# A change to a kernel

A Trainium2 kernel in raw Bass. Each change is traced through the code before it is run; then its result is given, and at the end why.

## The inputs

The reference program's inputs, by name, type and shape:

~~~text
L0_attn_hidden_states: float32 [2, 512, 512]
L0_attn_in_proj_w: float32 [18560, 512]
L0_attn_conv_w: float32 [10240, 1, 4]
L0_attn_conv_b: float32 [10240]
L0_attn_dt_bias: float32 [128]
L0_attn_D: float32 [128]
L0_attn_norm_w: float32 [8192]
L0_attn_out_proj_w: float32 [512, 8192]
L0_ffn_w1: float32 [1376, 512]
L0_ffn_w3: float32 [1376, 512]
L0_ffn_w2: float32 [512, 1376]
L0_ffn_lora_A1: float32 [16, 512]
L0_ffn_lora_B1: float32 [1376, 16]
L0_ffn_lora_A3: float32 [16, 512]
L0_ffn_lora_B3: float32 [1376, 16]
L0_ffn_lora_A2: float32 [16, 1376]
L0_ffn_lora_B2: float32 [512, 16]
~~~

## The kernel

This version passes the check below. Parts that the changes do not touch are left out, as marked.

~~~python
import concourse.bass as bass
from concourse import mybir
from contextlib import ExitStack
P = 128
BATCH, SEQ, DM = 2, 512, 512
CHUNK = 128
NC = SEQ // CHUNK
KT = DM // P
NH, HD, NS, NG = 128, 64, 128, 8
INTER = NH * HD
GH = NH // NG
GC = GH * HD
CT = GC // P
NBLK = CT + 2
BLK_B, BLK_C = CT, CT + 1
# ... lines 16 to 18 left out
QUADS = GH // 4
# ... lines 20 to 24 left out
W_X, W_GATE, W_OUT = NBLK, 2 * KT, CT
# ... lines 26 to 30 left out
BATCH_SLICES = 1 + NG * UNIT_SLICES + FFN_SLICES
RAW = 4
STEP_BLOCKS = [[0, 1, 2], [3, 4, 5], [6, 7], [BLK_B, BLK_C]]
AHEAD = 3
XW_SLOT = [0, 1, 2, 0, 1, 2, 0, 1, 2, 1]
def slot_before(k):
    return max(j for j in range(-NBLK, k) if XW_SLOT[j] == XW_SLOT[k])
class Unit:
    def __init__(self, c, a=0, i=None):
        self.c, self.a, self.i = c, a, i
    def back(self, n=1):
        return Unit(self.c - n, self.a, self.i)
    def value(self, per_unit, k):
        if self.i is None:
            return per_unit * self.c + k
        return self.i * (per_unit * self.a) + (per_unit * self.c + k)
    @property
    def parity(self):
        return self.c % 2
def wait(eng, sem, value):
    if isinstance(value, int) and value <= 0:
        return
    eng.wait_ge(sem, value)
def build(nc, x_in, w_stream, dt_w, f_stream, params, head_rows, const_f, const_seg, out):
# ... lines 55 to 57 left out
    with ctx:
# ... lines 59 to 65 left out
        gw_h = sb("gw_h", [P, W_GATE, 512], f32r)
        gw_l = sb("gw_l", [P, W_GATE, 512], f32r)
        wo_h = sb("wo_h", [P, W_OUT, 512], f32r)
        wo_l = sb("wo_l", [P, W_OUT, 512], f32r)
# ... lines 70 to 77 left out
        dts = sb("dts", [P, 4 * NC + 1, NH])
        gs = sb("gs", [P, 2, 4 * NC + 1, GH])
        cpar = sb("cpar", [P, 2, NBLK * 5])
        nw = sb("nw", [P, 2, CT])
        cs_r = sb("cs_r", [P, 2, QUADS, 512], bf16)
        cs_l = sb("cs_l", [P, 2, QUADS, P], bf16)
# ... lines 84 to 87 left out
        pm = sb("pm", [P, QUADS, 4, CHUNK])
# ... lines 89 to 112 left out
        s_xhi, s_fhi, s_slice, s_turn = sem("s_xhi"), sem("s_fhi"), sem("s_slice"), sem("s_turn")
# ... lines 114 to 118 left out
        s_gs, s_exp, s_tap0, s_yhi = sem("s_gs"), sem("s_exp"), sem("s_tap0"), sem("s_yhi")
        s_silu, s_sg, s_xev, s_sq = sem("s_silu"), sem("s_sg"), sem("s_xev"), sem("s_sq")
# ... lines 121 to 136 left out
        N_SEG, N_TAP = NC * QUADS, NBLK * (TAPS - 1)
        N_XEV = NBLK - 1
# ... lines 139 to 142 left out
        def rings():
            xp, m = [], []
            for c in range(NC):
                xp += [("conv", k) for k in STEP_BLOCKS[c]] + [("gate", (c, 0)), ("gate", (c, 1))]
# ... lines 147 to 149 left out
                m += [("x", k) for k in STEP_BLOCKS[c] if k != BLK_C]
                m += [("st", (c, 0)), ("st", (c, 1))] if c + 1 < NC else []
            assert len(xp) % 2 == 0 and len(m) % 2 == 0
            return {what: n % 2 for n, what in enumerate(xp)}, {what: n % 2 for n, what in enumerate(m)}
        XP_BANK, M_BANK = rings()
        xp_bank = lambda kind, k: XP_BANK[kind, k]
# ... lines 156 to 169 stand in the diff
                for c in range(NC):
                    for kind, off, k in step_slices(c, ga < NG, ga > 0):
                        index[kind, ga + off, k] = n
                        n += 1
            assert n == 1 + NG * UNIT_SLICES
            return index
        INDEX = stream_index()
        def place(b, kind, unit, k):
            def at(g):
                if kind == "x" and k < AHEAD and g == 0:
                    return k if b == 0 else AHEAD + (b - 1) * BATCH_SLICES + INDEX["x", NG, k]
                return AHEAD + b * BATCH_SLICES + INDEX[kind, g, k]
            g = unit.c - b * NG
            if unit.i is None:
                return Unit(at(g))
            a1, a2, a3 = (at(g + unit.a * i) for i in (1, 2, 3))
            assert a3 - a2 == a2 - a1
            return Unit(a1 - (a2 - a1), a2 - a1, unit.i)
        def dt_place(b):
            return Unit(AHEAD + b * BATCH_SLICES)
        def ffn_place(b, k, o=None):
            base = AHEAD + 1 + b * BATCH_SLICES + NG * UNIT_SLICES
# ... lines 192 to 201 stand in the diff
                enter(i)
                for r in range(2):
                    for c in range(NC):
                        step(b, c, Unit(first + r, 2, i), Unit(first + r - 1, 2, i))
# ... lines 206 to 211 stand in the diff
            if c:
                return ub, c - 1
            return None if ub.i is None and ub.c == b * NG else (ub.back(), NC - 1)
        def turn(at):
            return Unit(at.c // RAW, at.a // RAW, at.i)
        def hidden_tiles(eng, b, step):
            for o in range(OT % 2 + 2):
                step(b, Unit(o))
            with eng.Fori(1, OT // 2) as i:
                for r in range(2):
                    step(b, Unit(OT % 2 + r, 2, i))
        def of_batch(b, o):
            return Unit(b * OT + o.c, o.a, o.i)
# ... lines 225 to 233 left out
        def _(sp):
            sp.dma_start(cf[:], const_f.rearrange("n p l -> p n l")).then_inc(s_const, 16)
            for n in range(3):
                sp.dma_start(pm[:, n, :, :], const_seg[n].rearrange("p (a l) -> p a l", a=4)).then_inc(s_const, 16)
            sp.dma_start(dts[:, R_D, :], head_rows[2:3, :].to_broadcast([P, NH])).then_inc(s_const, 16)
            def load_raw(at, src):
                wait(sp, s_slice, at.value(1, 1 - RAW))
                sp.dma_start(raw[:, at.c % RAW, :], src).then_inc(s_raw[at.c % RAW], 16)
            def group(b, unit):
                return Unit(unit.c - b * NG, unit.a, unit.i)
            def load_slice(b, kind, unit, k):
                row = {"x": 0, "gate": W_X, "out": W_X + W_GATE}[kind] + k
                load_raw(place(b, kind, unit, k), w_stream[group(b, unit).value(UNIT_SLICES, row)])
            def load_conv_par(b, unit):
                wait(sp, s_tap, unit.value(N_TAP, -N_TAP))
                sp.dma_start(cpar[:, unit.parity, :], params[group(b, unit).value(1, 0)][:, 0:NBLK * 5]).then_inc(s_par[unit.parity], 16)
            def load_norm_w(b, unit):
                wait(sp, s_omm, unit.value(NC, -NC))
                sp.dma_start(nw[:, unit.parity, :], params[group(b, unit).value(1, 0)][:, NBLK * 5:]).then_inc(s_nw[unit.parity], 16)
            def load_cs(b, unit, c):
                wait(sp, s_seg, unit.value(N_SEG, (c - 1) * QUADS))
                d, h0 = c % 2, group(b, unit).value(GH, 0)
                sp.dma_start(cs_r[0:3, d, :, :].rearrange("p q n -> p (q n)"),
                             css[b, :, c, bass.ds(h0, GH), :].rearrange("p h l -> p (h l)")).then_inc(s_cs[d], 16)
                for p in range(3):
                    sp.dma_start(cs_l[3 + 4 * p:7 + 4 * p, d, :, :],
                                 css[b, p, c, bass.ds(h0, GH), :].rearrange("(q j) l -> j q l", j=4)).then_inc(s_cs[d], 16)
            def step(b, c, ua, ub):
                if ub is not None and c + 1 < NC:
                    load_cs(b, ub, c + 1)
                if ua is not None and c + 1 == NC:
                    load_cs(b, ua, 0)
                    load_conv_par(b, Unit(ua.c + 1, ua.a, ua.i))
                if ua is not None and c == 1:
                    load_norm_w(b, ua)
                base = ua if ua is not None else Unit(ub.c + 1, ub.a, ub.i)
                for kind, off, k in step_slices(c, ua is not None, ub is not None):
                    load_slice(b, kind, Unit(base.c + off, base.a, base.i), k)
            def load_x(b):
                for j in range(NC):
                    sp.dma_start(xtok[:, 0, j, 0:DM], x_in[b, j * P:(j + 1) * P, :]).then_inc(s_xin, 16)
            for b in range(BATCH):
                wait(sp, s_ln, 4 * NC * b)
                load_x(b)
                for n in range(2):
                    sp.dma_start(yacc[:, n * NH:(n + 1) * NH], head_rows[n:n + 1, :].to_broadcast([P, NH])).then_inc(s_xin, 16)
                if b == 0:
                    for k in range(AHEAD):
                        load_slice(b, "x", Unit(0), k)
                    load_conv_par(b, Unit(0))
                load_raw(dt_place(b), dt_w)
                for p in range(3):
                    wait(sp, s_dtc, N_DTC * b + 6 + 2 * p)
# ... lines 287 to 293 stand in the diff
                def hidden(b, o):
                    for k in range(TILE_SLICES):
                        load_raw(ffn_place(b, k, o), f_stream[o.value(TILE_SLICES, 1 + k)])
                hidden_tiles(sp, b, hidden)
                load_raw(ffn_place(b, FFN_SLICES - 1), f_stream[FFN_SLICES - 1])
                for j in range(NC):
                    wait(sp, s_ln, NC * (4 * b + 3) + j + 1)
                    sp.dma_start(out[b, j * P:(j + 1) * P, :], acc[:, j, :]).then_inc(s_out, 16)
            sp.wait_ge(s_out, BATCH * N_OUT_DMA)
            sp.wait_ge(s_par[0], 16 * (BATCH * NG // 2 + 1))
        @block.gpsimd
        def _(pool):
# ... lines 306 to 313 left out
            def low(at, hi, lo, s_high, count):
                wait(pool, s_high, count)
                pool.tensor_tensor(lo, raw[:, at.c % RAW, :], hi.bitcast(fp32), ALU.subtract).then_inc(s_slice, 1)
            def split_slice(b, kind, unit, k):
                at = place(b, kind, unit, k)
                if kind == "x":
                    wait(pool, s_xblk, unit.value(NBLK, slot_before(k) + 1))
                    split(at, xw_h[:, XW_SLOT[k], :], xw_l[:, XW_SLOT[k], :], s_xhi, unit.value(NBLK, k + 1))
                elif kind == "gate":
                    low(at, gw_h[:, k, :], gw_l[:, k, :], s_ghi, unit.value(W_GATE, k + 1))
                else:
                    if k == 0:
                        scale(b, unit, 0)
                    if k + 1 < W_OUT:
                        scale(b, unit, k + 1)
                    low(at, wo_h[:, k, :], wo_l[:, k, :], s_ohi, unit.value(W_OUT, k + 1))
            def scale(b, unit, k):
                at = place(b, "out", unit, k)
                if k == 0:
                    wait(pool, s_nw[unit.parity], Unit(unit.c // 2, unit.a // 2, unit.i).value(16, 16))
                wait(pool, s_raw[at.c % RAW], turn(at).value(16, 16))
                src = raw[:, at.c % RAW, :]
                pool.tensor_tensor(src, src, nw[:, unit.parity, k:k + 1].to_broadcast([P, 512]), ALU.mult).then_inc(s_scaled, 1)
# ... lines 337 to 345 left out
            def decayed(u, c):
                wait(pool, s_xdt, u.value(NC, c + 1))
                wait(pool, s_smm, u.value(2 * (NC - 1), 2 * c))
                pool.tensor_tensor(by_head(xdec[:]), by_head(xdt[:]), heads(gs[:, u.parity, R_DEC + c, :]),
                                   ALU.mult).then_inc(s_xdec, 1)
            def step(b, c, ua, ub):
                lag = lagging(b, c, ub)
                if lag:
                    rstd(*lag)
                if ub is not None and c + 1 < NC:
                    decayed(ub, c)
                base = ua if ua is not None else Unit(ub.c + 1, ub.a, ub.i)
                for kind, off, k in step_slices(c, ua is not None, ub is not None):
                    split_slice(b, kind, Unit(base.c + off, base.a, base.i), k)
# ... lines 360 to 366 left out
            for b in range(BATCH):
                wait(pool, s_out, N_OUT_DMA * b)
                pool.memset(acc[:], 0.0).then_inc(s_zero, 1)
                if b == 0:
                    for k in range(AHEAD):
                        split_slice(b, "x", Unit(0), k)
# ... lines 373 to 379 stand in the diff
                wait(pool, s_omm, (b + 1) * NG * NC)
                split(ffn_place(b, 0), gw_h[:, 4, :], gw_l[:, 4, :], s_fhi, N_FHI * b + 2)
                def hidden(b, o):
# ... lines 383 to 393 left out
        def _(act):
            def conv_first_tap(u, k, n):
                d = u.parity
                wait(act, s_xblk, u.value(NBLK, k + 1))
                if k == 0:
                    wait(act, s_par[d], Unit(u.c // 2, u.a // 2, u.i).value(16, 16))
                free_conv_slot(act, u, k, n)
                act.activation(conv[:, n, :], XP[xp_bank("conv", k)][:], ACT.Identity, bias=cpar[:, d, 5 * k + 4:5 * k + 5],
                               scale=cpar[:, d, 5 * k + 3:5 * k + 4]).then_inc(s_tap0, 1)
            def free_conv_slot(eng, u, k, n):
                c = step_of(k)
                prev = [kk for kk in STEP_BLOCKS[c - 1][n:n + 1] if kk < CT] if c else []
                if prev:
                    wait(eng, s_xtr, u.value(N_XEV, prev[0] + 1))
                elif c == 0 and n < 2:
                    wait(eng, s_silu, u.value(NBLK, -(2 - n) + 1))
                elif c == 0:
                    wait(eng, s_xtr, u.value(N_XEV, STEP_BLOCKS[1][2] + 1 - N_XEV))
            def conv_silu(u, k, n):
                wait(act, s_tap, u.value(N_TAP, 3 * k + 3))
                if k < CT:
                    dst = conv[:, n, :]
                elif k == BLK_B:
                    wait(act, s_cbm, u.value(1, 0))
                    wait(act, s_xtr, u.value(N_XEV, 0))
                    dst = b_ch[:]
                else:
                    dst = c_ch[:, u.parity, :]
                act.activation(dst, conv[:, n, :], ACT.Silu).then_inc(s_silu, 1)
            def keep_tokens(u, k):
                wait(act, s_xtr, u.value(N_XEV, k + 1))
                src = MB[m_bank("x", k)][:]
                if k < CT:
                    if k == 0:
                        wait(act, s_yin, u.value(NC, -NC))
                    act.copy(xtok[:, u.parity, :, k * P:(k + 1) * P], src.rearrange("p (c n) -> p c n", c=NC)).then_inc(s_xev, 1)
                else:
                    wait(act, s_smm, u.value(2 * (NC - 1), 0))
                    act.copy(b_tok[:], src).then_inc(s_xev, 1)
            def decay(u, c, q):
                wait(act, s_seg, u.value(N_SEG, c * QUADS + q + 1))
                wait(act, s_ymm, u.value(2 * NC, 2 * (c - 1) + q // 2 + 1))
                act.activation(pm[:, q, :, :], SG[q % 2][:].rearrange("p (j l) -> p j l", j=4), ACT.Exp).then_inc(s_exp, 1)
            def gate(u, c, h):
                wait(act, s_gmm, u.value(2 * NC, 2 * c + h + 1))
                wait(act, s_yg, u.value(2 * NC, 2 * (c - 1) + h + 1))
                wait(act, s_sq, u.value(2 * NC, 2 * (c - 1) + h + 1))
                act.activation(sg[:, h * HALF:(h + 1) * HALF], XP[xp_bank("gate", (c, h))][:], ACT.Silu).then_inc(s_sg, 1)
            def y_high(u, c, h):
                wait(act, s_ytr, u.value(2 * NC, 2 * c + h + 1))
                wait(act, s_omm, u.value(NC, c))
                act.copy(yT_h[:, 4 * h:4 * h + 4, :], MB[m_bank("y", (c, h))][:].rearrange("p (k n) -> p k n", k=4)).then_inc(s_yhi, 1)
            def squares(u, c, h):
                wait(act, s_yg, u.value(2 * NC, 2 * c + h + 1))
                wait(act, s_rst, u.value(3 * NC, 3 * (c - 1) + 1))
                act.activation(sg[:, h * HALF:(h + 1) * HALF], yacc[:, h * HALF:(h + 1) * HALF], ACT.Square, accum_out=ssq[:, h:h + 1]).then_inc(s_sq, 1)
            def weights_high(at, dst, s_high):
                wait(act, s_raw[at.c % RAW], turn(at).value(16, 16))
                act.copy(dst, raw[:, at.c % RAW, :]).then_inc(s_high, 1)
            def out_high(b, u, k):
                if k == 0:
                    wait(act, s_omm, u.value(NC, 0))
                wait(act, s_scaled, u.value(W_OUT, k + 1))
                act.copy(wo_h[:, k, :], raw[:, place(b, "out", u, k).c % RAW, :]).then_inc(s_ohi, 1)
            def gate_high(b, u, k):
# ... lines 459 to 471 stand in the diff
                    conv_first_tap(ua, k, n)
                if lag:
                    y_high(*lag, 0)
                    y_high(*lag, 1)
                for n, k in enumerate(blocks[1:2]):
                    conv_first_tap(ua, k, n + 1)
# ... lines 478 to 505 stand in the diff
                    act.copy(xT_h[:, kt, :], bank[kt][:]).then_inc(s_trh, 1)
            for b in range(BATCH):
                input_high(2 * b)
# ... lines 509 to 511 left out
                act.activation(xdec[:, 512:1024], xdec[:, 0:512], ACT.Ln, bias=1.0).then_inc(s_sp, 1)
                for n, row in enumerate((R_E, R_DEC, R_CD)):
                    wait(act, s_csm, 4 * b + n + 1)
                    act.activation(dts[:, row:row + NC, :], bank[5 + n][:].rearrange("p (c h) -> p c h", c=NC), ACT.Exp).then_inc(s_dexp, 1)
# ... lines 516 to 522 stand in the diff
                wait(act, f_low, b + 1)
                act.activation(wo_h[:, 2, :], bank[3][:], ACT.Copy, scale=2.0).then_inc(f_lowh, 1)
                def tile_high(b, o):
                    wait(act, f_down, of_batch(b, o).value(1, -1))
                    for n, slot in enumerate((4 + o.c % 2, o.c % 2)):
                        weights_high(ffn_place(b, 2 + n, o), wo_h[:, slot, :], s_whi)
                def hidden(b, o):
# ... lines 530 to 536 left out
                    act.copy(yT_h[:, 4 * d:4 * d + 4, :].rearrange("p a n -> p (a n)"), sg[:, 512:1024]).then_inc(f_hi, 1)
# ... lines 538 to 541 left out
        def _(dve):
            def conv_taps(u, k, n):
                d = u.parity
                src = XP[xp_bank("conv", k)]
                for tap in range(TAPS - 1):
                    sh = tap + 1
                    if tap == 0:
                        wait(dve, s_tap0, u.value(NBLK, k + 1))
                    else:
                        wait(dve, s_tap, u.value(N_TAP, 3 * k + tap))
                    w = 5 * k + (TAPS - 1 - sh)
                    dve.scalar_tensor_tensor(conv[:, n, sh:], src[:, 0:SEQ - sh], cpar[:, d, w:w + 1], conv[:, n, sh:],
                                             op0=ALU.mult, op1=ALU.add).then_inc(s_tap, 1)
            def with_dt(u, c):
                if c == 0:
                    wait(dve, s_xev, u.value(N_XEV, N_XEV))
                    wait(dve, s_gs, u.value(1, 1))
                wait(dve, s_ymm, u.value(2 * NC, 2 * c))
                wait(dve, s_xdec, u.value(NC - 1, min(c, NC - 1)))
                dve.tensor_tensor(by_head(xdt[:]), by_head(xtok[:, u.parity, c, :]), heads(gs[:, u.parity, R_DT + c, :]),
                                  ALU.mult).then_inc(s_xdt, 1)
            def with_d(u, c):
                wait(dve, s_ytr, u.value(2 * NC, 2 * c))
                wait(dve, s_sq, u.value(2 * NC, 2 * c))
                dve.tensor_tensor(by_head(yacc[:]), by_head(xtok[:, u.parity, c, :]), heads(gs[:, u.parity, R_D, :]),
# ... lines 567 to 572 left out
            def scores(u, c, q):
                wait(dve, s_exp, u.value(N_SEG, c * QUADS + q + 1))
                if c == 0 and q == 0:
                    wait(dve, s_cb, u.value(1, 1))
                dve.tensor_tensor(pm[:, q, :, :], pm[:, q, :, :], cb[:, c:c + 1, :].to_broadcast([P, 4, CHUNK]),
                                  ALU.mult).then_inc(s_pm, 1)
# ... lines 579 to 583 left out
            def y_half(u, c, h):
                half = slice(h * HALF, (h + 1) * HALF)
                hs = slice(h * HH, (h + 1) * HH)
                wait(dve, s_ymm, u.value(2 * NC, 2 * c + h + 1))
                wait(dve, s_yin, u.value(NC, c + 1))
                dve.tensor_tensor(yacc[:, half], YD[:], yacc[:, half], ALU.add).then_inc(s_ych, 1)
                if c:
                    dve.tensor_tensor(by_head(ytmp[:]), by_head(YO[:]), heads(gs[:, u.parity, R_E + c, hs]),
                                      ALU.mult).then_inc(s_ych, 1)
                    wait(dve, s_ych, u.value(N_YCH, n_ych(c, h, 1) + 1))
                    dve.tensor_tensor(yacc[:, half], yacc[:, half], ytmp[:], ALU.add).then_inc(s_ych, 1)
                    wait(dve, s_ych, u.value(N_YCH, n_ych(c, h, 2) + 1))
                else:
                    wait(dve, s_ych, u.value(N_YCH, n_ych(c, h, 0) + 1))
                wait(dve, s_sg, u.value(2 * NC, 2 * c + h + 1))
                dve.tensor_tensor(yacc[:, half], yacc[:, half], sg[:, half], ALU.mult).then_inc(s_yg, 1)
            def state(u, c):
                at = 0 if c == 0 else 2 + 3 * (c - 1)
                wait(dve, s_ymm, u.value(2 * NC, 2 * c + 2))
                if c:
                    dve.tensor_tensor(by_head(st[:]), by_head(st[:]), heads(gs[:, u.parity, R_CD + c, :]),
                                      ALU.mult).then_inc(s_st, 1)
                    wait(dve, s_st, u.value(N_ST, at + 1))
                for h in range(2):
                    half = slice(h * HALF, (h + 1) * HALF)
                    wait(dve, s_smm, u.value(2 * (NC - 1), 2 * c + h + 1))
                    src = MB[m_bank("st", (c, h))]
                    if c:
# ... lines 612 to 617 stand in the diff
                if ub is not None:
                    if c == 0:
                        wait(dve, s_cbm, ub.value(1, 1))
                        dve.tensor_copy(cb[:], MB[m_bank("cb", 0)][:].rearrange("p (c l) -> p c l", c=NC)).then_inc(s_cb, 1)
# ... lines 622 to 639 stand in the diff
                y_half(ub, c, 1)
                if c + 1 < NC:
                    state(ub, c)
            def stats(n, j, src):
# ... lines 644 to 646 left out
            def normalise(n, j, dst, src, residual=None):
# ... lines 648 to 650 left out
                if residual is not None:
# ... lines 652 to 662 left out
            for d in range(2):
                for q in range(QUADS):
                    dve.tensor_copy(cs_r[:, d, q, :].rearrange("p (j l) -> p j l", j=4), pm[:, 1, :, :]).then_inc(s_init, 1)
                    dve.tensor_copy(cs_l[:, d, q, :], pm[:, 2, 0, :]).then_inc(s_init, 1)
            for b in range(BATCH):
# ... lines 668 to 686 left out
                link(dve.tensor_scalar(dts[:, 0:NC, :], rows(z), DT_MIN, DT_MAX, ALU.max, ALU.min), 4)
                link(dve.tensor_tensor(rows(dA), dts[:, 0:NC, :], every(1), ALU.mult), 5)
                dve.wait_ge(s_csm, 4 * b + 4)
                link(dve.tensor_copy(cs_part(0), bank[4][:]), 6)
                link(dve.tensor_tensor(st[:, 0:512], bank[4][:], cs_part(0), ALU.subtract), 7)
                link(dve.tensor_copy(cs_part(1), st[:, 0:512]), 8)
                link(dve.tensor_tensor(st[:, 512:1024], st[:, 0:512], cs_part(1), ALU.subtract), 9)
# ... lines 694 to 700 stand in the diff
                add_out(last, NC - 1)
                dve.wait_ge(s_acc, NG * NC * (b + 1))
                for j in range(NC):
# ... lines 704 to 739 left out
        def _(pe):
# ... lines 741 to 746 left out
            def enter(i):
                for key, (s, n, k, u) in held.items():
                    held[key] = (s, n, k, Unit(u.c - 2, 2, i))
                enter.seen = dict(held)
            def leave(i):
                for key, (s, n, k, u) in held.items():
                    s0, n0, k0, u0 = enter.seen[key]
                    assert s is s0 and k == k0 and u.c == u0.c + 2
                    held[key] = (s, n, k, Unit(u.c + 2 * i))
            def products3(out, lhs, rhs, first=True, last=True):
                (lh, ll), (rh, rl) = lhs, rhs
                pe.matmul(out, lh, rh, start=first, stop=False)
                pe.matmul(out, ll, rh, start=False, stop=False)
                return pe.matmul(out, lh, rl, start=False, stop=last)
            def project(u, k, at):
                take(xp_bank("conv", k), "xp", s_tap, N_TAP, 3 * k + 3, u)
                wait(pe, s_slice, at.value(1, 1))
                n = XW_SLOT[k]
                for kt in range(KT):
                    col = slice(kt * P, (kt + 1) * P)
                    mm = products3(XP[xp_bank("conv", k)][:], (xw_h[:, n, col], xw_l[:, n, col]),
                                   (xT_h[:, kt, :], xT_l[:, kt, :]), kt == 0, kt == KT - 1)
                mm.then_inc(s_xblk, 1)
            def gate(b, u, c, h):
                take(xp_bank("gate", (c, h)), "xp", s_sg, 2 * NC, 2 * c + h + 1, u)
                if c == 0 and h == 0:
                    wait(pe, s_slice, place(b, "gate", u, W_GATE - 1).value(1, 1))
                for kt in range(KT):
                    tok = slice(c * P, (c + 1) * P)
                    mm = products3(XP[xp_bank("gate", (c, h))][:], (xT_h[:, kt, tok], xT_l[:, kt, tok]),
                                   (gw_h[:, 2 * kt + h, :], gw_l[:, 2 * kt + h, :]), kt == 0, kt == KT - 1)
                mm.then_inc(s_gmm, 1)
            def exponents(u, c, q):
                if q == 0:
                    wait(pe, s_cs[c % 2], u.value(128, 64 * (c // 2) + 64))
                wait(pe, s_exp, u.value(N_SEG, c * QUADS + q - 1))
                pe.matmul(SG[q % 2][:], cs_l[:, c % 2, q, :], cs_r[:, c % 2, q, :], start=True, stop=False)
                pe.matmul(SG[q % 2][:], id_b[:], mask_b[:].rearrange("p a l -> p (a l)"), start=False, stop=True).then_inc(s_seg, 1)
            def y_half(u, c, h):
                prev = n_ych(c, 0, 1 if c else 0) + 1 if h else (n_ych(c - 1, 1, 1 if c > 1 else 0) + 1 if c else n_ych(NC - 1, 1, 1) + 1 - N_YCH)
                wait(pe, s_ych, u.value(N_YCH, prev))
                if c:
                    wait(pe, s_st, u.value(N_ST, 2 + 3 * (c - 1)))
                    pe.matmul(YO[:], c_ch[:, u.parity, c * P:(c + 1) * P], st[:, h * HALF:(h + 1) * HALF], start=True, stop=True)
                wait(pe, s_xdt, u.value(NC, c + 1))
                for n in range(HH):
                    head = h * HH + n
                    q, j = divmod(head, 4)
                    if j == 0:
                        wait(pe, s_pm, u.value(N_SEG, c * QUADS + q + 1))
                    mm = pe.matmul(YD[:, n * HD:(n + 1) * HD], pm[:, q, j, :], xdt[:, head * HD:(head + 1) * HD], start=True, stop=True)
                mm.then_inc(s_ymm, 1)
            def transpose_y(u, c, h):
                wait(pe, s_yg, u.value(2 * NC, 2 * c + h + 1))
                take(m_bank("y", (c, h)), "m", s_ylo, 2 * NC, 2 * c + h + 1, u)
                for n in range(4):
                    k = 4 * h + n
                    mm = pe.transpose(MB[m_bank("y", (c, h))][:, n * P:(n + 1) * P], yacc[:, k * P:(k + 1) * P], IDENT)
# ... lines 805 to 813 stand in the diff
                                   k == 0, k == CT - 1)
                mm.then_inc(s_omm, 1)
            def transpose_x(u, k, n):
                wait(pe, s_silu, u.value(NBLK, k + 1))
                take(m_bank("x", k), "m", s_xev, N_XEV, k + 1, u)
                src = conv[:, n, :] if k < CT else b_ch[:]
                for c in range(NC):
                    mm = pe.transpose(MB[m_bank("x", k)][:, c * P:(c + 1) * P], src[:, c * P:(c + 1) * P], IDENT)
                mm.then_inc(s_xtr, 1)
            def states(u, c):
                wait(pe, s_xdec, u.value(NC - 1, c + 1))
                for h in range(2):
                    take(m_bank("st", (c, h)), "m", s_st, N_ST, (0 if c == 0 else 3 * c) + h + 1, u)
                    pe.matmul(MB[m_bank("st", (c, h))][:], b_tok[:, c * P:(c + 1) * P], xdec[:, h * HALF:(h + 1) * HALF],
                              start=True, stop=True).then_inc(s_smm, 1)
            def score_base(u):
                take(m_bank("cb", 0), "m", s_cb, 1, 1, u)
                wait(pe, s_silu, u.value(NBLK, NBLK))
                for c in range(NC):
# ... lines 833 to 841 stand in the diff
                        wait(pe, s_xev, ub.value(N_XEV, N_XEV))
                    exponents(ub, c, 0)
                    exponents(ub, c, 1)
                for k in blocks[:1]:
                    project(ua, k, place(b, "x", ua, k))
                if lag:
                    transpose_y(*lag, 0)
                    transpose_y(*lag, 1)
                for k in blocks[1:2]:
                    project(ua, k, place(b, "x", ua, k))
                if ub is not None:
                    exponents(ub, c, 2)
                    exponents(ub, c, 3)
                for k in blocks[2:]:
                    project(ua, k, place(b, "x", ua, k))
                if lag:
                    project_out(b, *lag)
                if ub is not None:
                    gate(b, ub, c, 0)
                    y_half(ub, c, 0)
                    gate(b, ub, c, 1)
                for n, k in enumerate(blocks[:2]):
                    if k != BLK_C:
                        transpose_x(ua, k, n)
                if ub is not None:
                    y_half(ub, c, 1)
                for n, k in enumerate(blocks[2:]):
                    transpose_x(ua, k, n + 2)
                if ub is not None:
                    if c + 1 < NC:
                        states(ub, c)
# ... lines 873 to 880 left out
            pe.wait_ge(s_init, 2 + 4 * QUADS)
            for b in range(BATCH):
                transpose_input(2 * b)
                pe.wait_ge(s_trl, KT * (2 * b + 1))
                wait(pe, s_slice, dt_place(b).value(1, 1))
# ... lines 886 to 895 left out
                for j in range(NC):
                    mm = pe.matmul(bank[4][:, j * P:(j + 1) * P], sg[:, j * P:(j + 1) * P], TRI_LE, start=True, stop=True)
                mm.then_inc(s_csm, 1)
# ... lines 899 to 905 stand in the diff
                project_out(b, last, NC - 1)
                transpose_input(2 * b + 1)
                pe.wait_ge(s_trl, KT * (2 * b + 2))
                wait(pe, s_slice, ffn_place(b, 0).value(1, 1))
# ... lines 910 to 914 left out
                def up(b, o):
                    oo, d = of_batch(b, o), o.c % 2
                    wait(pe, f_g, oo.value(1, 0))
                    for n in range(2):
                        wait(pe, s_slice, ffn_place(b, n, o).value(1, 1))
# ... lines 920 to 922 left out
                    wait(pe, s_slice, ffn_place(b, 2, o).value(1, 1))
# ... lines 924 to 927 left out
                def down(b, o):
                    oo, d = of_batch(b, o), o.c % 2
                    start = o.i is None and o.c == 0
                    wait(pe, s_slice, ffn_place(b, 3, o).value(1, 1))
# ... lines 932 to 941 left out
                def hidden(b, o):
                    up(b, o)
                    if o.i is not None or o.c:
                        down(b, o.back())
                hidden_tiles(pe, b, hidden)
                down(b, Unit(OT - 1))
# ... lines 948 to 952 left out
                wait(pe, s_slice, ffn_place(b, FFN_SLICES - 1).value(1, 1))
# ... lines 954 to 957 left out
def kernel(L0_attn_hidden_states, L0_attn_in_proj_w, L0_attn_conv_w, L0_attn_conv_b, L0_attn_dt_bias, L0_attn_D,
# ... lines 959 to 965 left out
    conv_dim = INTER + 2 * NG * NS
    w_in = np.asarray(L0_attn_in_proj_w)
    def rows_of(first, count):
        return w_in[first:first + count].reshape(count, KT, P).transpose(2, 1, 0)
    def channels(g, k):
        if k < CT:
            return g * GC + k * P
        return INTER + (k - CT) * NG * NS + g * NS
    w_out = np.asarray(L0_attn_out_proj_w)
    stream = np.empty((NG * UNIT_SLICES + AHEAD, P, 512), f32)
    for g in range(NG):
        at = g * UNIT_SLICES
        for k in range(NBLK):
            stream[at + k] = rows_of(INTER + channels(g, k), P).reshape(P, 512)
        gate = rows_of(g * GC, GC)
        for kt in range(KT):
            for h in range(2):
                stream[at + W_X + 2 * kt + h] = gate[:, kt, h * HALF:(h + 1) * HALF]
        for k in range(CT):
            c0 = g * GC + k * P
            stream[at + W_X + W_GATE + k] = w_out[:, c0:c0 + P].T
    stream[NG * UNIT_SLICES:] = stream[0:AHEAD]
# ... lines 988 to 991 left out
    params = np.empty((NG + 1, P, NBLK * 5 + CT), f32)
    for g in range(NG + 1):
        for k in range(NBLK):
            c0 = channels(g % NG, k)
            params[g, :, 5 * k:5 * k + TAPS] = conv_w[c0:c0 + P]
            params[g, :, 5 * k + TAPS] = conv_b[c0:c0 + P]
        for k in range(CT):
            c0 = (g % NG) * GC + k * P
            params[g, :, NBLK * 5 + k] = norm_w[c0:c0 + P]
# ... lines 1001 to 1031 left out
    args = {n: nc.dram_tensor(n, a.shape, _mybir.dt.from_np(a.dtype), kind="ExternalInput").ap() for n, a in arrays.items()}
# ... lines 1033 to 1036 left out
~~~

## The check

Each version is built for the chip and then run in the instruction-level simulator with its race detector on. The run must end, and the outputs must be finite and agree with the reference within bounds. A version can fail by a data race, a semaphore race, a deadlock, NaN or inf, wrong values, a read of memory that it has not written, or a refusal by the build. The simulator fills memory that was never written with NaN and refuses most reads of bytes that still belong to an earlier tile.

## Change 1, to the kernel above

~~~diff
--- before.py
+++ after.py
@@ -156,14 +156,14 @@
         m_bank = lambda kind, k: M_BANK[kind, k]
         step_of = lambda k: next(c for c in range(NC) if k in STEP_BLOCKS[c])
         STREAM = [
-            [("x", 0, k) for k in (3, 4, 5)] + [("out", -1, k) for k in range(W_OUT)],
-            [("x", 0, 6), ("x", 0, 7), ("x", 0, BLK_B)],
+            [("gate", -1, k) for k in range(4, W_GATE)] + [("x", 0, k) for k in (3, 4, 5)] + [("out", -1, k) for k in range(6)],
+            [("out", -1, k) for k in range(6, W_OUT)] + [("x", 0, 6), ("x", 0, 7), ("x", 0, BLK_B)],
             [("x", 0, BLK_C)],
-            [("x", 1, k) for k in range(AHEAD)] + [("gate", 0, k) for k in range(W_GATE)],
+            [("x", 1, k) for k in range(AHEAD)] + [("gate", 0, k) for k in range(4)],
         ]
         def step_slices(c, has_a, has_b):
             return [(kind, off, k) for kind, off, k in STREAM[c]
-                    if (has_b if kind == "out" else has_a)]
+                    if (has_b if kind != "x" and off == -1 else has_a)]
         def stream_index():
             index, n = {}, 1
             for ga in range(NG + 1):
@@ -192,10 +192,9 @@
             if o is None:
                 return Unit(base + k)
             return Unit(base + 1 + TILE_SLICES * o.c + k, TILE_SLICES * o.a, o.i)
-        def schedule(eng, b, step, enter=lambda i: None, leave=lambda i: None):
+        def schedule(eng, b, first_unit, step, enter=lambda i: None, leave=lambda i: None):
             first = b * NG
-            for c in range(NC):
-                step(b, c, Unit(first), None)
+            first_unit(b, Unit(first))
             for c in range(NC):
                 step(b, c, Unit(first + 1), Unit(first))
             with eng.Fori(1, NG // 2) as i:
@@ -206,6 +205,13 @@
             leave(NG // 2 - 1)
             for c in range(NC):
                 step(b, c, None, Unit(first + NG - 1))
+        def by_steps(step):
+            def first_unit(b, u):
+                for c in range(NC):
+                    step(b, c, u, None)
+            return first_unit
+        def slot_of(k):
+            return STEP_BLOCKS[step_of(k)].index(k)
         def lagging(b, c, ub):
             if ub is None:
                 return None
@@ -287,7 +293,7 @@
                     sp.dma_start(css[b, p].rearrange("c h l -> h c l"),
                                  cs_part(p).rearrange("h (c l) -> h c l", c=NC)).then_inc(s_scr, 16)
                 wait(sp, s_scr, 48 * (b + 1))
-                schedule(sp, b, step)
+                schedule(sp, b, by_steps(step), step)
                 wait(sp, s_acc, (b + 1) * NG * NC)
                 load_x(b)
                 load_raw(ffn_place(b, 0), f_stream[0])
@@ -373,7 +379,7 @@
                 norm_scale(4 * b)
                 wait(pool, f_end, b)
                 split(dt_place(b), gw_h[:, 0, :], gw_l[:, 0, :], s_fhi, N_FHI * b + 1)
-                schedule(pool, b, step)
+                schedule(pool, b, by_steps(step), step)
                 rstd(Unit((b + 1) * NG - 1), NC - 1)
                 norm_scale(4 * b + 1)
                 norm_scale(4 * b + 2)
@@ -459,13 +465,41 @@
                 if k == 0:
                     wait(act, s_gmm, u.value(2 * NC, 0))
                 weights_high(place(b, "gate", u, k), gw_h[:, k, :], s_ghi)
+            def unit_heads(b, u):
+                g = Unit(u.c - b * NG, u.a, u.i)
+                act.copy(gs[:, u.parity, :, :], dts[:, :, bass.ds(g.value(GH, 0), GH)]).then_inc(s_gs, 1)
+            def first_unit(b, u):
+                unit_heads(b, u)
+                for k in range(NBLK + 2):
+                    if k < NBLK:
+                        conv_first_tap(u, k, slot_of(k))
+                    if 0 < k <= NBLK:
+                        conv_silu(u, k - 1, slot_of(k - 1))
+                    if 2 <= k < NBLK + 1:
+                        keep_tokens(u, k - 2)
+                for k in range(4):
+                    gate_high(b, u, k)
+            def last_scan(b, c, ub):
+                lag = lagging(b, c, ub)
+                for q in range(QUADS):
+                    decay(ub, c, q)
+                if c == 0:
+                    for k in range(4, W_GATE):
+                        gate_high(b, ub, k)
+                gate(ub, c, 0)
+                gate(ub, c, 1)
+                y_high(*lag, 0)
+                y_high(*lag, 1)
+                for k in {0: range(6), 1: range(6, W_OUT)}.get(c, ()):
+                    out_high(b, ub, k)
+                squares(ub, c, 0)
+                squares(ub, c, 1)
             def step(b, c, ua, ub):
                 lag = lagging(b, c, ub)
-                blocks = STEP_BLOCKS[c] if ua is not None else []
+                if ua is None:
+                    return last_scan(b, c, ub)
+                blocks = STEP_BLOCKS[c]
                 if ub is not None:
-                    if c == 0:
-                        g = Unit(ub.c - b * NG, ub.a, ub.i)
-                        act.copy(gs[:, ub.parity, :, :], dts[:, :, bass.ds(g.value(GH, 0), GH)]).then_inc(s_gs, 1)
                     decay(ub, c, 0)
                     decay(ub, c, 1)
                 for n, k in enumerate(blocks[:1]):
@@ -478,28 +512,29 @@
                 if ub is not None:
                     decay(ub, c, 2)
                     decay(ub, c, 3)
+                for k in range(4, W_GATE) if c == 0 else ():
+                    gate_high(b, ub, k)
+                for k in range(6, W_OUT) if c == 1 else ():
+                    out_high(b, ub, k)
                 for n, k in enumerate(blocks[2:]):
                     conv_first_tap(ua, k, n + 2)
                 for n, k in enumerate(blocks):
                     conv_silu(ua, k, n)
-                outs, gates = c == 0 and ub is not None, c == NC - 1 and ua is not None
-                for k in range(W_OUT // 2) if outs else ():
+                for k in range(4) if c == 0 else ():
                     out_high(b, ub, k)
-                if ub is not None:
-                    gate(ub, c, 0)
-                    gate(ub, c, 1)
-                for k in range(W_GATE // 2) if gates else ():
-                    gate_high(b, ua, k)
+                gate(ub, c, 0)
+                gate(ub, c, 1)
                 for k in blocks:
                     if k != BLK_C:
                         keep_tokens(ua, k)
-                for k in range(W_OUT // 2, W_OUT) if outs else ():
+                for k in range(4, 6) if c == 0 else ():
                     out_high(b, ub, k)
-                for k in range(W_GATE // 2, W_GATE) if gates else ():
-                    gate_high(b, ua, k)
-                if ub is not None:
-                    squares(ub, c, 0)
-                    squares(ub, c, 1)
+                if c == NC - 1:
+                    unit_heads(b, ua)
+                    for k in range(4):
+                        gate_high(b, ua, k)
+                squares(ub, c, 0)
+                squares(ub, c, 1)
             def input_high(n):
                 for kt in range(KT):
                     wait(act, s_tr, KT * n + kt + 1)
@@ -516,7 +551,7 @@
                 wait(act, s_dexp, 3 * (b + 1))
                 wait(act, s_dtc, N_DTC * b + 4)
                 wait(act, s_const, 16 * 5)
-                schedule(act, b, step)
+                schedule(act, b, first_unit, step)
                 for h in range(2):
                     y_high(Unit((b + 1) * NG - 1), NC - 1, h)
                 input_high(2 * b + 1)
@@ -612,6 +647,9 @@
                         dve.tensor_tensor(st[:, half], src[:], st[:, half], ALU.add).then_inc(s_st, 1)
                     else:
                         dve.tensor_copy(st[:, half], src[:]).then_inc(s_st, 1)
+            def first_unit(b, u):
+                for k in range(NBLK):
+                    conv_taps(u, k, slot_of(k))
             def step(b, c, ua, ub):
                 lag = lagging(b, c, ub)
                 blocks = STEP_BLOCKS[c] if ua is not None else []
@@ -622,18 +660,21 @@
                     with_dt(ub, c)
                 for n, k in enumerate(blocks[:1]):
                     conv_taps(ua, k, n)
+                if ua is None:
+                    for q in range(QUADS):
+                        scores(ub, c, q)
                 if lag:
                     y_low(*lag, 0)
                     y_low(*lag, 1)
                 for n, k in enumerate(blocks[1:]):
                     conv_taps(ua, k, n + 1)
-                if ub is None:
-                    return
-                scores(ub, c, 0)
-                scores(ub, c, 1)
+                if ua is not None:
+                    scores(ub, c, 0)
+                    scores(ub, c, 1)
                 with_d(ub, c)
-                scores(ub, c, 2)
-                scores(ub, c, 3)
+                if ua is not None:
+                    scores(ub, c, 2)
+                    scores(ub, c, 3)
                 if lag:
                     add_out(*lag)
                 y_half(ub, c, 0)
@@ -694,7 +735,7 @@
                 link(dve.tensor_copy(cs_part(2), st[:, 512:1024]), 10)
                 dve.wait_ge(s_scr, 48 * (b + 1))
                 dve.wait_ge(s_zero, b + 1)
-                schedule(dve, b, step)
+                schedule(dve, b, first_unit, step)
                 last = Unit((b + 1) * NG - 1)
                 y_low(last, NC - 1, 0)
                 y_low(last, NC - 1, 1)
@@ -805,9 +846,9 @@
                 mm.then_inc(s_ytr, 1)
             def project_out(b, u, c):
                 take(m_bank("out", c), "m", s_acc, NC, c + 1, u)
-                if c == 0:
-                    wait(pe, s_slice, place(b, "out", u, W_OUT - 1).value(1, 1))
                 for k in range(CT):
+                    if c == 0:
+                        wait(pe, s_slice, place(b, "out", u, k).value(1, 1))
                     if k % 4 == 0:
                         wait(pe, s_ylo, u.value(2 * NC, 2 * c + k // 4 + 1))
                     mm = products3(MB[m_bank("out", c)][:], (yT_h[:, k, :], yT_l[:, k, :]), (wo_h[:, k, :], wo_l[:, k, :]),
@@ -833,9 +874,35 @@
                     tok = slice(c * P, (c + 1) * P)
                     mm = pe.matmul(MB[m_bank("cb", 0)][:, tok], b_ch[:, tok], c_ch[:, u.parity, tok], start=True, stop=True)
                 mm.then_inc(s_cbm, 1)
+            def first_unit(b, u):
+                for k in range(NBLK + 1):
+                    if k < NBLK:
+                        project(u, k, place(b, "x", u, k))
+                    if k >= 2:
+                        transpose_x(u, k - 2, slot_of(k - 2))
+            def last_scan(b, c, ub):
+                lag = lagging(b, c, ub)
+                if c == 0:
+                    score_base(ub)
+                    wait(pe, s_xev, ub.value(N_XEV, N_XEV))
+                exponents(ub, c, 0)
+                exponents(ub, c, 1)
+                gate(b, ub, c, 0)
+                exponents(ub, c, 2)
+                exponents(ub, c, 3)
+                gate(b, ub, c, 1)
+                transpose_y(*lag, 0)
+                transpose_y(*lag, 1)
+                project_out(b, *lag)
+                y_half(ub, c, 0)
+                y_half(ub, c, 1)
+                if c + 1 < NC:
+                    states(ub, c)
             def step(b, c, ua, ub):
                 lag = lagging(b, c, ub)
-                blocks = STEP_BLOCKS[c] if ua is not None else []
+                if ua is None:
+                    return last_scan(b, c, ub)
+                blocks = STEP_BLOCKS[c]
                 if ub is not None:
                     if c == 0:
                         score_base(ub)
@@ -899,7 +966,7 @@
                 pe.wait_ge(s_dexp, 3 * (b + 1))
                 pe.wait_ge(s_dtc, N_DTC * (b + 1))
                 held.clear()
-                schedule(pe, b, step, enter, leave)
+                schedule(pe, b, first_unit, step, enter, leave)
                 last = Unit((b + 1) * NG - 1)
                 transpose_y(last, NC - 1, 0)
                 transpose_y(last, NC - 1, 1)
~~~

### Trace

1. The diff, hunk by hunk.
 - STREAM and `step_slices`: order of weight slices in `raw`, `s_slice`, `s_raw`. Gate slices 4..7 move to the next unit's step 0, out 6..7 to step 1.
 - `schedule` takes `first_unit`; SP and Pool wrap it with `by_steps`. `slot_of` gives the conv slot.
 - ACT: `unit_heads` (gs, `s_gs`), `first_unit`, `last_scan`, reordered `step` (gw_h, wo_h, `s_ghi`, `s_ohi`).
 - DVE: `first_unit`, with the `scores` of the last scan moved.
 - PE: `project_out` waits per slice; new `first_unit` and `last_scan` (SG, XP, MB banks).

2. Stream count. For ga=0: 3 + 3 + 1 + 7 = 14. For ga=1..7: step 0 has 4+3+6=13, step 1 has 2+3=5, then 1, then 3+4=7, so 26. For ga=8: 4+6+2=12. The sum is 14+182+12=208=8·26, so `assert n == 1 + NG * UNIT_SLICES` holds for UNIT_SLICES=26. In the loop ua has g=2..7 and ub has g=1..6. Gates 4..7 of g sit at ga=g+1, at most 7, so spacing is 52 and `a3 - a2 == a2 - a1` holds. 52 is divisible by RAW=4, so `turn` stays whole.

3. Does the moved `act.copy(gs...)` overwrite gs under a reader? For ua it writes ua's parity, last used by ua-2. ACT has just run `gate(ub, 3, h)`, which waits `s_yg` of ub's step 2. DVE computes that after all of ua-2, and DVE's `with_dt` has waited on Pool's `s_xdec`. The readers are done. Unit 0 is copied in `first_unit`, units 1..7 at c=3; each is counted once before `wait(dve, s_gs, u.value(1, 1))`.

4. First unit, trip k=0: `project(0)`, `conv_first_tap(0)`, `conv_taps(0)`. Middle trip k=3: ACT wants slot 0, and `free_conv_slot` waits `s_xtr` ≥ 1. PE gives that in its trip 2, `transpose_x(0)`, which needs the silu of block 0, issued in ACT's trip 1. Trip k=9: slot 1 waits `s_xtr` ≥ 8, given by `transpose_x(7)` in PE trip 9, which needs the silu of block 7 from ACT trip 8. Last: PE k=10 transposes block 8; ACT k=10 runs the silu of block 9 and `keep_tokens(8)`. No cycle, and each slot rewrite has its wait.

5. XW slots and conv banks there: Pool's split of block 9 waits `s_xblk` ≥ 8 (slot 1 last held block 7). From the printed ring order the conv banks run 0,1,0,1 and so on, and `take` names the earlier holder. The body of `take` is left out, but its arguments are those already in use.

6. Steady step, gates. Can gate_high(4..7) overwrite gw_h in use? The k==0 wait, `s_gmm` ≥ 8u, came before them in ACT's order; the Trainium skill's PSUM page gives ScalarE a strict FIFO queue. `weights_high` also waits for the DMA. At c=0 PE issues exponents 2 and 3 before `gate(b, ub, c, 0)`, and ACT runs decay 2 and 3 before gate_high(4). PE's wait for gate slice 7 is therefore reachable.

7. Steady step, out slices. Pool's k=5 trip calls `scale(b, unit, 6)` before its low, and that needs a load SP issues in its step 1. SP first runs `load_cs`, waiting for the four exponents of c=0, and `load_norm_w`, waiting `s_omm` ≥ 4·ub, which is the lagging projection. Neither needs out slice 5 of ub. The load itself waits for the low of out 2. It closes. ACT's out_high(7) at c=1 needs scale(7), after Pool's `rstd` and `decayed(ub, 1)`; their producers are ACT's c=0 squares, DVE's `add_out` at c=0 and `with_dt` c=1, and PE's states of c=0. No later ACT instruction is among them.

8. Last scan, unit 7 of batch 0, c=0. PE order: `exponents(ub, c, 0)`, `exponents(ub, c, 1)`, `gate(b, ub, c, 0)`, then `exponents(ub, c, 2)`. ACT order: `decay` for q=0..3, then `for k in range(4, W_GATE): gate_high(b, ub, k)`. Is the second half of the gate weights ready when PE asks for it?

9. Values. `gate` at c=0, h=0 holds `wait(pe, s_slice, place(b, "gate", u, W_GATE - 1).value(1, 1))`. Gate 7 of g=7 is at ga=8, step 0, the fourth slice. Pool reaches it by `low(at, gw_h[:, k, :], ..., s_ghi, unit.value(W_GATE, k + 1))`. Already gate 4 needs `s_ghi` ≥ 56+5=61. ACT has given 60: seven full units of 8 plus gates 0..3 of unit 7 at the loop's last c=3. The 61st comes only from ACT's gate_high(4).

10. ACT before that: decay(0) needs `s_seg` ≥ 7·16+1=113, decay(1) 114, and both exponents are issued. decay(2) executes `wait(act, s_seg, ...)` for 115. `s_seg` is incremented only by `exponents`, and the 115th increment is exponents(ub, 0, 2), behind the stalled gate in PE's program. The Trainium skill's TensorE page allows LDWEIGHTS to be pulled ahead but keeps matmuls in program order, so exponent 2 cannot pass.

11. Could other slices raise `s_slice` far enough? Pool works its stream in order and stands at gate 4; SP only loads raw and adds nothing to `s_slice`. Cycle: PE gate → Pool low → ACT gate_high → ACT decay(2) → PE exponents(2) → PE gate. No timing avoids it.

12. Remaining places. Per-slice waits in `project_out` are each at or below the former wait and precede the matmul that reads that slice. DVE's earlier `scores` wait on `s_exp` and would merely stall behind ACT. No new operand breaks a memory rule: ACT and PE use the same buffers as before.

13. Weighing: the first unit and the six loop steps close, so the run should get through to the last unit of batch 0. There the cycle of step 11 is certain on every schedule, and no earlier race was found. The forecast is a deadlock.

Verdict before the run: it deadlocks (chance of passing: 3 in 100).

### Result

The version deadlocked.

~~~text
DeadlockException: Deadlock detected!
simulate(): machine quiescent with 48 timeline(s) still parked — deadlock:
  core 0 I-12164: parked on SemWait { wait: SyncWait { sync_type: semaphore, id: 116, ant_name: Some("s_slice"), wait_mode: sem_ge_imm, wait_value: Some(204), wait_reg: None }, receive_overhead_ns: 29 }
  core 0 I-1218
~~~

## Trying a fix

Steps 9 to 11 hold. The `s_slice` wait of 204 is PE's for gate 7 of unit 7: place 3 + 200, plus one. The message is cut after `I-1218`. ACT must issue `gate_high(4)` to `gate_high(7)` before `decay(2)`; moving them leaves PE's interleaving intact.

~~~diff
--- before.py
+++ after.py
@@ -482,9 +482,9 @@
             def last_scan(b, c, ub):
                 lag = lagging(b, c, ub)
-                for q in range(QUADS):
-                    decay(ub, c, q)
                 if c == 0:
                     for k in range(4, W_GATE):
                         gate_high(b, ub, k)
+                for q in range(QUADS):
+                    decay(ub, c, q)
                 gate(ub, c, 0)
                 gate(ub, c, 1)
~~~

The four `gate_high` calls wait only for loads, which need gates 0 to 3 finished by Pool. Pool can then reach `s_slice` 204, PE passes its gate and issues exponent 2. The `s_gmm` wait at `k == 0` still precedes every overwrite. Out slices 6 and 7 follow `y_high` at c=1 and close too. The risk is the unrun remainder: the end of batch 0, its hidden tiles and batch 1. Chance of passing: 86 in 100.

The patched version passed the check.

The run confirms that the moved `gate_high` calls close the fault; the patched version was not run on a chip. The patch cures it and keeps PE's interleaving, but decays 0 and 1 now also stand behind the gate copies, which the cure did not need. "ACT must issue" is too strong: issuing exponents 2 and 3 before `gate(b, ub, c, 0)` in PE's `last_scan` would also break the cycle.

## Why change 1 failed

An engine that prepares an operand must not first wait for work that the consumer issues behind its own wait for that operand. This follows from the code's waits and the in-order ScalarE and matmul issue in the skill pages. Before the change, all gate slices were split at `c == NC - 1`, which for slices 4 to 7 is one step earlier than now, and PE issued all four exponents before its gate. A chip would hang on the same cycle (not run).

The trace in hindsight. The forecast was right, and steps 8 to 11 decided it. Step 5 rested on `take`, whose body is left out, and step 7 on `rstd`, likewise left out. The pass of the patched version, which keeps the new first unit, stream order and per-slice waits, reports no fault in them under the simulator, though no run tested those hunks alone.

To carry over. When weight preparation moves later in a stream and a separate tail step is written for it, compare the tail's order on each engine with the loop's: before it has prepared the weights, a preparing engine must not wait for work that the consuming engine issues after its own wait for those weights.
